# A change to a kernel

A Trainium2 kernel in raw Bass. Each change is traced through the code before it is run; then its result is given, and at the end why.

## The inputs

From the reference program:

~~~python
kernel_name = 'mk_dlrm_tower_d1_rec_r8_a99a77'
~~~

The reference program's inputs, by name, type and shape:

~~~text
dense_ctx: float32 [2048, 16]
ids: int32 [2048, 32]
tbl_0: float32 [125000, 64]
tbl_1: float32 [1000, 64]
tbl_2: float32 [1000, 64]
tbl_3: float32 [1000, 64]
tbl_4: float32 [12500, 64]
tbl_5: float32 [1250, 64]
tbl_6: float32 [12500, 64]
tbl_7: float32 [1250, 64]
tbl_8: float32 [1250, 64]
tbl_9: float32 [1000, 64]
tbl_10: float32 [1000, 64]
tbl_11: float32 [125000, 64]
tbl_12: float32 [12500, 64]
tbl_13: float32 [125000, 64]
tbl_14: float32 [12500, 64]
tbl_15: float32 [1000, 64]
tbl_16: float32 [1000, 64]
tbl_17: float32 [12500, 64]
tbl_18: float32 [12500, 64]
tbl_19: float32 [12500, 64]
tbl_20: float32 [1250, 64]
tbl_21: float32 [12500, 64]
tbl_22: float32 [1000, 64]
tbl_23: float32 [1000, 64]
tbl_24: float32 [1250, 64]
tbl_25: float32 [1000, 64]
tbl_26: float32 [1000, 64]
tbl_27: float32 [1000, 64]
tbl_28: float32 [1250, 64]
tbl_29: float32 [1250, 64]
tbl_30: float32 [1250, 64]
tbl_31: float32 [1000, 64]
W_top1: float32 [512, 512]
b_top1: float32 [512]
W_top2: float32 [512, 256]
b_top2: float32 [256]
W_top3: float32 [256, 1]
L0_rec_w: float32 [496, 64, 64]
~~~

## The kernel

This version passes the check below. Lines that stand in the diff are not repeated here, as marked.

~~~python
from contextlib import ExitStack
import concourse.bass as bass
from concourse import mybir
# ... lines 4 to 112 stand in the diff
    LOW, UP = slice(0, EMBED), slice(EMBED, P)
    with ExitStack() as stack:
        def sb(name, shape, dt=F32):
            return stack.enter_context(nc.sbuf_tensor(name, shape, dt))
        def sem(name):
            return stack.enter_context(nc.semaphore(name))
        const_sb = sb("const_sb", [P, const.shape[1]])
# ... lines 120 to 145 stand in the diff
        gathered = [sem(f"gathered{s}") for s in range(G_SLOTS)]
# ... lines 147 to 152 stand in the diff
        reduced = sem("reduced")
        z_out = sem("z_out")
# ... lines 155 to 169 stand in the diff
            pool.nop(nofuse=True)
            def gather(n, k):
                t, m = n // DUOS, DUOS - 1 - n % DUOS
# ... lines 173 to 398 stand in the diff
    from concourse.bass_utils import run_bass_kernel_spmd
    nc = bacc.Bacc("TRN2", target_bir_lowering=False, num_devices=1)
    a = {k: np.asarray(v) for k, v in inputs.items()}
    const = np.zeros((P, P + 122), np.float32)
    const[:, :P] = np.eye(P, dtype=np.float32)
    const[:EMBED, P + 30] = 1
    const[EMBED:, P + 31] = 1
# ... lines 406 to 432 stand in the diff
        "b2": a["b_top2"].reshape(HID2 // P, P).T,
        "ctx": a["dense_ctx"].T,
    }
    for f in range(FIELDS):
        arrays[f"tbl_{f}"] = a[f"tbl_{f}"]
    arrays = {f"in_{k}": np.ascontiguousarray(v) for k, v in arrays.items()}
    ap = {k: nc.dram_tensor(k, v.shape, mybir.dt.from_np(v.dtype), kind="ExternalInput").ap()
          for k, v in arrays.items()}
    out = nc.dram_tensor("out_y", (1, BATCH), mybir.dt.float32, kind="ExternalOutput").ap()
    dlrm_tower(nc, ap["in_const"], ap["in_ids"], ap["in_w"], ap["in_w1"], ap["in_w2"], ap["in_w3"], ap["in_b1"],
               ap["in_b2"], ap["in_ctx"], [ap[f"in_tbl_{f}"] for f in range(FIELDS)], out)
    r = run_bass_kernel_spmd(nc, [arrays], core_ids=[0])
    return r.results[0]["out_y"].reshape(BATCH, 1)
~~~

## The check

Each version is built for the chip and then run in the instruction-level simulator with its race detector on. The run must end, and the outputs must be finite and agree with the reference within bounds. A version can fail by a data race, a semaphore race, a deadlock, NaN or inf, wrong values, a read of memory that it has not written, or a refusal by the build. The simulator fills memory that was never written with NaN and refuses most reads of bytes that still belong to an earlier tile.

## Change 1, to the kernel above

~~~diff
--- before.py
+++ after.py
@@ -4,109 +4,169 @@
 BATCH, FIELDS, EMBED, CTX = 2048, 32, 64, 16
 HID1, HID2 = 512, 256
 P = 128
-TILE = 512
-TILES = BATCH // TILE
-SUBS = TILE // P
+FULL, HALF = 512, 256
+WIDTHS = (HALF, FULL, FULL, FULL, HALF)
+TILES = len(WIDTHS)
+FIRST_COL = [sum(WIDTHS[:t]) for t in range(TILES)]
 DUOS, QUADS = FIELDS // 2, FIELDS // 4
-HALF, BLOCK = EMBED // 2, 32
+PART, BLOCK = EMBED // 2, 32
 PAIRS = FIELDS * (FIELDS - 1) // 2
 KTILES = 4
 MLP_STEPS = HID1 // P + HID2 // P + 1
-GATHERS = 16 * 2 * SUBS
-def ahead(n):
-    return 2 if n < 10 else 3 if n < DUOS else G_SLOTS
 def pair_index(i, j):
+    i, j = min(i, j), max(i, j)
     return i * (FIELDS - 1) - i * (i - 1) // 2 + j - i - 1
-def order_pieces():
-    pieces = []
-    for m in range(DUOS - 1, 1, -1):
-        if m % 2 == 0:
-            pieces.append(("duo", m, m + 1))
-        pieces += [("low", m, q) for q in range(QUADS - 1, m // 2, -1)]
-    pieces.insert(len(pieces) - 2, ("duo", 0, 1))
-    return pieces + [("low", m, q) for q in range(QUADS - 1, 0, -1) for m in (1, 0)]
-SECOND = {"duo": "twin", "low": "high"}
-PIECES = order_pieces()
-ROUND = 4
-ROUNDS = 2 * len(PIECES) // ROUND
-UNITS = []
-for _r in range(ROUNDS):
-    _two = PIECES[2 * _r:2 * _r + 2]
-    UNITS += _two + [(SECOND[_k], _a, _b) for _k, _a, _b in _two]
-NUNIT = len(UNITS)
-def duos_of(u):
-    kind, m, q = UNITS[u]
-    return (m, q) if kind in ("duo", "twin") else (m, 2 * q, 2 * q + 1)
-def moved_of(u):
-    kind, m, q = UNITS[u]
-    return (m, q) if kind in ("duo", "twin") else (m,)
-FIRST_OF_DUO = [min(u for u in range(NUNIT) if m in duos_of(u)) for m in range(DUOS)]
-FINAL_OF_DUO = [max(u for u in range(NUNIT) if m in moved_of(u)) for m in range(DUOS)]
-FIRST_OF_QUAD = [min((u for u, (k, _, q) in enumerate(UNITS) if k == "low" and q == Q), default=-1) for Q in range(QUADS)]
-FINAL_OF_QUAD = [max((u for u, (k, _, q) in enumerate(UNITS) if k == "high" and q == Q), default=-1) for Q in range(QUADS)]
-ROUNDS_KT = ROUNDS // KTILES
+def order_groups():
+    low = []
+    for m in range(13, 1, -1):
+        low += [(m, q) for q in range(QUADS - 1, m // 2, -1)]
+    low += [(m, q) for q in range(QUADS - 1, 0, -1) for m in (1, 0)]
+    groups = [("low", low[k:k + 2]) for k in range(0, len(low), 2)]
+    for at, q in ((2, 7), (7, 5), (18, 3), (29, 1)):
+        groups.insert(at, ("star", (q, q - 1)))
+    return groups
+GROUPS = order_groups()
+NGROUP = len(GROUPS)
+SLOTS4 = 4
+def star_units(qa, qb):
+    a, b = [4 * qa + k for k in range(4)], [4 * qb + k for k in range(4)]
+    return [((a[2], (a[0], a[1])), (a[1], (a[0], a[3]))),
+            ((b[0], (b[2], b[3])), (b[1], (b[0], b[3]))),
+            ((b[2], (b[1], b[3])), (a[3], (a[0], a[2])))]
+def rounds_of(t):
+    return NGROUP if WIDTHS[t] == FULL else NGROUP // 2
+def groups_of(t, r):
+    return (r,) if WIDTHS[t] == FULL else (2 * r, 2 * r + 1)
+def steps_of(t, r):
+    if WIDTHS[t] == FULL:
+        return [(r, (p,)) for p in range(4 if GROUPS[r][0] == "low" else 3)]
+    return [(g, (j, j + 2) if GROUPS[g][0] == "low" or j == 0 else (j,)) for g in (2 * r, 2 * r + 1) for j in range(2)]
+ROUND0 = [sum(rounds_of(k) for k in range(t)) for t in range(TILES + 1)]
+ROUNDS = [(t, r) for t in range(TILES) for r in range(rounds_of(t))]
+STEP0 = [0]
+for _t, _r in ROUNDS:
+    STEP0.append(STEP0[-1] + len(steps_of(_t, _r)))
+STEPS = [(g, k) for g, (t, r) in enumerate(ROUNDS) for k in range(len(steps_of(t, r)))]
+ROUNDS_KT = 8
+Z_TILES = [rounds_of(t) // ROUNDS_KT for t in range(TILES)]
+Z0 = [sum(Z_TILES[:t]) for t in range(TILES + 1)]
+def sources(g, p):
+    kind, what = GROUPS[g]
+    if kind == "low":
+        return (what[p % 2][0],)
+    return tuple(side[0] // 2 for side in star_units(*what)[p])
+def duos_needed(g, p):
+    kind, what = GROUPS[g]
+    if kind == "low":
+        m, q = what[p % 2]
+        return (m, 2 * q, 2 * q + 1)
+    return tuple({f // 2 for s, fs in star_units(*what)[p] for f in (s, *fs)})
+def quad_of(g, p):
+    return GROUPS[g][1][p % 2][1] if GROUPS[g][0] == "low" else None
+def tile_steps(t):
+    return [(STEP0[ROUND0[t] + r] + k, g, ps) for r in range(rounds_of(t)) for k, (g, ps) in enumerate(steps_of(t, r))]
+FIRST_DUO = [[min(n for n, g, ps in tile_steps(t) if any(m in duos_needed(g, p) for p in ps)) for m in range(DUOS)] for t in range(TILES)]
+FIRST_SOURCE = [[min(n for n, g, ps in tile_steps(t) if any(m in sources(g, p) for p in ps)) for m in range(DUOS)] for t in range(TILES)]
+FINAL_DUO = [[max(n for n, g, ps in tile_steps(t) for p in ps if m in (sources(g, p) if GROUPS[g][0] == "low" else duos_needed(g, p)))
+              for m in range(DUOS)] for t in range(TILES)]
+FIRST_QUAD = [[min((n for n, g, ps in tile_steps(t) if any(quad_of(g, p) == q for p in ps)), default=-1) for q in range(QUADS)] for t in range(TILES)]
+FINAL_QUAD = [[max((n for n, g, ps in tile_steps(t) if any(quad_of(g, p) == q for p in ps)), default=-1) for q in range(QUADS)] for t in range(TILES)]
+STAR_GROUP = {what[0]: g for g, (kind, what) in enumerate(GROUPS) if kind == "star"}
+FINAL_STAR = [{q: max(n for n, g, ps in tile_steps(t) if g == STAR_GROUP[q]) for q in STAR_GROUP} for t in range(TILES)]
 W_SLOTS, W_PART = 64, 8
 W_PARTS = W_SLOTS // W_PART
+PARTS_TILE = NGROUP * SLOTS4 // W_PART
 MAIN = 3
-P_SLOTS = 16
+P_ROUNDS = 4
 PAST = 3
-LAG = 4
-E_SLOTS = 8
+E_SLOTS, MIX_SLOTS = 8, 4
 Q_SLOTS = 8
 G_SLOTS = 6
-FULL = [r for r in range(ROUNDS) if all(PIECES[2 * r + h][0] == "low" for h in range(2))]
-FOLDS = [(t, r) for t in range(TILES) for r in FULL if (t == TILES - 1 or r not in (9, 17, 25, 29)) and (t < TILES - 1 or r < ROUNDS - 3)]
-POOL_GATHERS = 4
-def z_row(u, x, n):
-    r, p = divmod(u, ROUND)
-    kt, rr = divmod(r, ROUNDS_KT)
-    return kt * P + 32 * (2 * (p % 2) + x) + 4 * rr + n + (2 if UNITS[u][0] == "twin" else 0)
-def w1_rows():
-    rows, ctx = [0] * (KTILES * P), 0
-    for u, (kind, m, q) in enumerate(UNITS):
-        for x in range(2):
-            for n in range(4 if kind in ("low", "high") else 2):
-                if kind == "twin" and n == x:
-                    rows[z_row(u, x, n)] = PAIRS + ctx
+def foldable(t, r):
+    return all(GROUPS[g][0] == "low" for g in groups_of(t, r))
+UNFOLDED = {0: range(16), 1: range(14), 2: (6, 14, 22, 28), 3: (6, 14, 22, 28), 4: range(13, 16)}
+FOLDS = [(t, r) for t, r in ROUNDS if foldable(t, r) and r not in UNFOLDED[t]]
+def z_place(t, g):
+    if WIDTHS[t] == FULL:
+        return g // ROUNDS_KT, g % ROUNDS_KT, g // ROUNDS_KT
+    k, rr = divmod(g // 2, ROUNDS_KT)
+    return k, rr, 2 * k + g % 2
+def z_row(rr, p, x, n, star):
+    return 32 * (2 * (p % 2) + x) + 4 * rr + n + (2 if star and p >= 2 else 0)
+def w1_rows(t):
+    rows = [0] * (KTILES * P)
+    ctx = 0
+    for g, (kind, what) in enumerate(GROUPS):
+        _, rr, kt = z_place(t, g)
+        if kind == "low":
+            for p, (m, q) in enumerate(what):
+                for x in range(2):
+                    for n in range(4):
+                        rows[kt * P + z_row(rr, p, x, n, False)] = pair_index(2 * m + x, 4 * q + n)
+        else:
+            for p, unit in enumerate(star_units(*what)):
+                for x, (s, fs) in enumerate(unit):
+                    for n, f in enumerate(fs):
+                        rows[kt * P + z_row(rr, p, x, n, True)] = pair_index(s, f)
+            for x in range(2):
+                for n in range(2):
+                    rows[kt * P + z_row(rr, 3, x, n, True)] = PAIRS + ctx
                     ctx += 1
-                elif kind == "twin":
-                    k = q if x == 0 else m
-                    rows[z_row(u, x, n)] = pair_index(2 * k, 2 * k + 1)
-                else:
-                    rows[z_row(u, x, n)] = pair_index(2 * m + x, 2 * q + n if kind == "duo" else 4 * q + n)
     return rows
-W1_ROWS = w1_rows()
-CTX_ROWS = [[(z % P, W1_ROWS[z] - PAIRS) for z in range(kt * P, kt * P + P) if W1_ROWS[z] >= PAIRS] for kt in range(KTILES)]
-DUO_ROUNDS = (-9, -7, -5, -3, -1, 1, 3, 5, 7, 9, 11, 13, 15, 17, 19, 21)
-MLP_ROUNDS = (6, 10, 14, 18, 22, 26, 30)
+STARS = [g for g in range(NGROUP) if GROUPS[g][0] == "star"]
+DUO_AT = {1: (-4, -2, -1, 0, 0, 2, 3, 4, 7, 9, 11, 13, 15, 17, 19, 21), 2: (-8, -6, -4, -2, 0, 2, 3, 4, 6, 8, 10, 12, 14, 16, 18, 20),
+          3: (-8, -6, -4, -2, 0, 2, 3, 4, 6, 8, 10, 12, 14, 16, 18, 20), 4: (-8, -7, -6, -5, -4, -3, -2, -1, 0, 2, 3, 4, 6, 7, 8, 9)}
+MIX_LEAD = 3
+MLP_AT = {1: (5, 9, 13, 17, 21, 25, 29), 2: (5, 9, 13, 17, 21, 25, 29), 3: (5, 9, 13, 17, 21, 25, 29), 4: (4, 5, 6, 8, 10, 11, 12)}
 def order_events():
     due = {}
+    def put(n, event):
+        due.setdefault(n, []).append(event)
     for t in range(TILES):
-        for j, r in enumerate(DUO_ROUNDS):
+        at = {}
+        for j in range(DUOS):
             m = DUOS - 1 - j
-            at = t * NUNIT + ROUND * r if t else min(FIRST_OF_DUO[m] - (j > 6), ROUND * (r + 1) if j > 12 else NUNIT)
-            due.setdefault(at, []).append(("duo", t, m))
+            n = max(FIRST_DUO[t][m] - 1, 0) if t == 0 else min(STEP0[ROUND0[t] + DUO_AT[t][j]], FIRST_DUO[t][m])
+            at[m] = max(n, at.get(m + 1, 0))
+            put(at[m], ("duo", t, m))
+        for q in range(QUADS - 1, -1, -1):
+            g = STAR_GROUP[q if q % 2 else q + 1]
+            star = g if WIDTHS[t] == FULL else g // 2
+            lead = (2 if WIDTHS[t] == FULL else 0) + q % 2
+            put(max(STEP0[max(ROUND0[t] + star - lead, 0)], at[2 * q]), ("mix", t, q))
         if t:
-            for n, r in enumerate(MLP_ROUNDS):
-                due.setdefault(t * NUNIT + ROUND * r, []).append(("mlp", t - 1, n))
+            for n, r in enumerate(MLP_AT[t]):
+                put(STEP0[ROUND0[t] + r], ("mlp", t - 1, n))
     ev = []
-    for t in range(TILES):
-        for u in range(NUNIT):
-            ev += due.get(t * NUNIT + u, [])
-            ev.append(("unit", t, u))
-            if u % ROUND == LAG - 1:
-                r = t * ROUNDS + u // ROUND - PAST
-                if r >= 0:
-                    ev.append(("reduce", r // ROUNDS, r % ROUNDS))
-                    if r % ROUNDS_KT == ROUNDS_KT - 1:
-                        ev.append(("z", r // ROUNDS, r % ROUNDS // ROUNDS_KT))
-    ev += [("reduce", TILES - 1, ROUNDS - k) for k in range(PAST, 0, -1)] + [("z", TILES - 1, KTILES - 1)]
+    for G, (t, r) in enumerate(ROUNDS):
+        for k in range(len(steps_of(t, r))):
+            ev += due.get(STEP0[G] + k, [])
+            ev.append(("step", G, k))
+        ev.append(("end", G, 0))
+        if G >= PAST:
+            ev.append(("reduce", G - PAST, 0))
+            pt, pr = ROUNDS[G - PAST]
+            if pr % ROUNDS_KT == ROUNDS_KT - 1:
+                ev.append(("z", pt, pr // ROUNDS_KT))
+    ev += [("reduce", len(ROUNDS) - k, 0) for k in range(PAST, 0, -1)] + [("z", TILES - 1, Z_TILES[-1] - 1)]
     return ev + [("mlp", TILES - 1, n) for n in range(MLP_STEPS)]
 EVENTS = order_events()
-EVICTED = {}
+EVICTED, MIXED = {}, {}
 for _e in EVENTS:
     if _e[0] in ("duo", "mlp"):
         EVICTED[_e] = len(EVICTED) + 1
+    elif _e[0] == "mix":
+        MIXED[_e] = len(MIXED) + 1
+def duo_number(t, m):
+    return DUOS * t + DUOS - 1 - m
+def gathers(t):
+    return 2 * WIDTHS[t] // P
+GATHERED = {}
+_count = [0] * G_SLOTS
+for _n in range(TILES * DUOS):
+    _count[_n % G_SLOTS] += 16 * gathers(_n // DUOS)
+    GATHERED[_n] = _count[_n % G_SLOTS]
+LEAD_GATHERS = 30
 def dlrm_tower(nc, const, ids, wsrc, w1, w2, w3, b1, b2, ctx_t, tables, out):
     F32, I32 = mybir.dt.float32, mybir.dt.int32
     ALU, ACT = mybir.AluOpType, mybir.ActivationFunctionType
@@ -120,26 +180,26 @@
         ident = const_sb[:, 0:P]
         sel_duo = const_sb[:, P:P + 62]
         sel_quad = const_sb[:, P + 62:P + 122]
-        idx = sb("idx", [P, TILES, FIELDS * SUBS], I32)
-        emb = sb("emb", [P, G_SLOTS, SUBS, P])
-        e_t = sb("e_t", [P, E_SLOTS, TILE])
-        quad_t = sb("quad_t", [P, Q_SLOTS, 2, TILE])
+        idx = sb("idx", [P, BATCH // P, FIELDS], I32)
+        emb = sb("emb", [P, G_SLOTS, FULL // P, P])
+        e_t = sb("e_t", [P, E_SLOTS + MIX_SLOTS, FULL])
+        quad_t = sb("quad_t", [P, Q_SLOTS, 2, FULL])
         w_sb = sb("w_sb", [P, W_SLOTS, P])
-        prod = sb("prod", [P, 2 * P_SLOTS, TILE])
-        y_sb = sb("y_sb", [1, TILE])
-        z_sb = sb("z_sb", [P, 2, KTILES, TILE])
-        h1 = sb("h1", [P, HID1 // P, TILE])
-        h2 = sb("h2", [P, HID2 // P, TILE])
+        prod = sb("prod", [P, 8 * P_ROUNDS, FULL])
+        z_sb = sb("z_sb", [P, 2, KTILES, FULL])
+        h1 = sb("h1", [P, HID1 // P, FULL])
+        h2 = sb("h2", [P, HID2 // P, FULL])
         w1_sb = sb("w1_sb", [P, KTILES, HID1])
         w2_sb = sb("w2_sb", [P, HID1 // P, HID2])
         w3_sb = sb("w3_sb", [P, HID2 // P])
         b1_sb = sb("b1_sb", [P, HID1 // P])
         b2_sb = sb("b2_sb", [P, HID2 // P])
-        main_ps = stack.enter_context(nc.psum_tensor("main_ps", [P, 2 * MAIN, TILE], F32))
-        z_ps = stack.enter_context(nc.psum_tensor("z_ps", [P, TILE], F32))
-        x_ps = stack.enter_context(nc.psum_tensor("x_ps", [P, TILE], F32))
+        main_ps = stack.enter_context(nc.psum_tensor("main_ps", [P, 2 * MAIN, FULL], F32))
+        z_ps = stack.enter_context(nc.psum_tensor("z_ps", [P, FULL], F32))
+        x_ps = stack.enter_context(nc.psum_tensor("x_ps", [P, FULL], F32))
         const_in = sem("const_in")
         mlp_in = sem("mlp_in")
+        w1_in = sem("w1_in")
         ctx_in = sem("ctx_in")
         idx_in = [sem("idx_first"), sem("idx_rest")]
         w_in = [sem(f"w_in{k}") for k in range(W_PARTS)]
@@ -147,6 +207,7 @@
         transposed = sem("transposed")
         kept = sem("kept")
         evicted = sem("evicted")
+        mixed = sem("mixed")
         mains = sem("mains")
         products = sem("products")
         dma_folded = [sem(f"dma_folded{k}") for k in range(4)]
@@ -155,15 +216,31 @@
         mlp_ps = sem("mlp_ps")
         y_out = sem("y_out")
         block = stack.enter_context(nc.Block())
-        def duo_number(t, m):
-            return DUOS * t + DUOS - 1 - m
-        def e_duo(t, m, n=1):
-            s = duo_number(t, m) % E_SLOTS
-            return e_t[:, s:s + n, :]
+        def e_place(t, m):
+            j = DUOS - 1 - m
+            return (j % E_SLOTS, 0) if WIDTHS[t] == FULL else (j // 2, HALF * (j % 2))
+        def e_duo(t, m):
+            s, c = e_place(t, m)
+            return e_t[:, s, c:c + WIDTHS[t]]
+        def mix(t, k):
+            return e_t[:, E_SLOTS + k, 0:WIDTHS[t]]
+        def two_of_e(t, first, second):
+            (s0, c0), (s1, c1) = first, second
+            flat = e_t[:, :, :].rearrange("p s n -> p (s n)")
+            a, b = s0 * FULL + c0, s1 * FULL + c1
+            return bass.AP(e_t, a, [list(flat.ap[0]), [b - a, 2], [1, WIDTHS[t]]])
+        def star_operand(t, qa, qb, p):
+            if p == 0:
+                return two_of_e(t, e_place(t, 2 * qa), (E_SLOTS, 0))
+            if p == 1:
+                return two_of_e(t, e_place(t, 2 * qb + 1), (E_SLOTS + 1, 0))
+            return two_of_e(t, (E_SLOTS + 2, 0), (E_SLOTS + 3, 0))
         def quad_slot(t, q):
             return ((QUADS - 1) * t + QUADS - 1 - q) % Q_SLOTS
         def mlp_bank(t, n):
-            return main_ps[:, n, :] if t == TILES - 1 and n < 2 * MAIN else x_ps[:, :]
+            return main_ps[:, n, 0:WIDTHS[t]] if t == TILES - 1 and n < 2 * MAIN else x_ps[:, 0:WIDTHS[t]]
+        def prod_tile(G, p, x):
+            return 8 * (G % P_ROUNDS) + 2 * p + x
         @block.gpsimd
         def _(pool):
             pool.wait_ge(idx_in[0], 16)
@@ -173,226 +250,300 @@
                 if n == DUOS and k == 0:
                     pool.wait_ge(idx_in[1], 16)
                     pool.nop(nofuse=True)
-                if n >= ahead(n) and k == 0:
-                    pool.wait_ge(transposed, n - ahead(n) + 1)
+                if n >= G_SLOTS and k == 0:
+                    pool.wait_ge(transposed, n - G_SLOTS + 1)
                     pool.nop(nofuse=True)
-                odd, s = divmod(k, SUBS)
-                f = 2 * m + odd
+                odd, s = divmod(k, WIDTHS[t] // P)
+                f, row = 2 * m + odd, FIRST_COL[t] // P + s
                 pool.indirect_dma_start(
                     out=emb[:, n % G_SLOTS, s, odd * EMBED:(odd + 1) * EMBED], out_offset=None,
-                    in_=tables[f], in_offset=bass.IndirectOffsetOnAxis(
-                        ap=idx[:, t, f * SUBS + s:f * SUBS + s + 1], axis=0),
+                    in_=tables[f], in_offset=bass.IndirectOffsetOnAxis(ap=idx[:, row, f:f + 1], axis=0),
                 ).then_inc(gathered[n % G_SLOTS], 16)
-            def fold(t, r):
-                n = FOLDS.index((t, r))
-                s = 2 * ((NUNIT * t + ROUND * r) % P_SLOTS)
-                pool.wait_ge(products, NUNIT * t + ROUND * (r + 1))
+            def fold(G):
+                n = FOLDS.index(ROUNDS[G])
+                s = prod_tile(G, 0, 0)
+                pool.wait_ge(products, STEP0[G + 1])
                 pool.nop(nofuse=True)
                 pool.dma_start(prod[:, s:s + 4, :].rearrange("p a n -> p (a n)"), prod[:, s + 4:s + 8, :].rearrange("p a n -> p (a n)"),
                                accum_op=ALU.add).then_inc(dma_folded[n % 4], 16)
-            todo = [(n, k) for n in range(TILES * DUOS) for k in range(2 * SUBS)]
-            seen = 0
-            for kind, t, n in EVENTS:
+            todo = [(n, k) for n in range(TILES * DUOS) for k in range(gathers(n // DUOS))]
+            total, seen = len(todo), 0
+            for kind, a, b in EVENTS:
                 if kind == "duo":
-                    seen = duo_number(t, n) + 1
-                elif kind == "unit" and n % ROUND == ROUND - 1:
-                    paced = t > 0 or n > 10 * ROUND
-                    room = len([g for g in todo if g[0] < seen + ahead(g[0])])
-                    for _ in range(min(room, POOL_GATHERS) if paced else room):
+                    seen = duo_number(a, b) + 1
+                elif kind == "end":
+                    goal = min(total, LEAD_GATHERS + 4 * (a + 1))
+                    while total - len(todo) < goal and todo[0][0] < seen + G_SLOTS:
                         gather(*todo.pop(0))
-                    if (t, n // ROUND) in FOLDS:
-                        fold(t, n // ROUND)
-                    elif paced:
-                        pool.wait_ge(products, NUNIT * t + n + 1)
-                        pool.nop(nofuse=True)
+                    if ROUNDS[a] in FOLDS:
+                        fold(a)
             for s in range(G_SLOTS):
-                pool.wait_ge(gathered[s], GATHERS * (TILES * DUOS // G_SLOTS))
+                pool.wait_ge(gathered[s], max(GATHERED[n] for n in range(TILES * DUOS) if n % G_SLOTS == s))
         @block.sync
         def _(sp):
-            sp.dma_start(idx[:, 0, :], ids[:, 0, :]).then_inc(idx_in[0], 16)
+            rows0 = WIDTHS[0] // P
+            sp.dma_start(idx[:, 0:rows0, :], ids[:, 0:rows0, :]).then_inc(idx_in[0], 16)
             sp.dma_start(const_sb[:, :], const).then_inc(const_in, 16)
             def load_weights(n):
                 if n >= W_PARTS:
-                    sp.wait_ge(mains, W_PART * (n - W_PARTS + 1))
-                a, s = W_PART * n % NUNIT, W_PART * (n % W_PARTS)
+                    t, k = divmod(n - W_PARTS, PARTS_TILE)
+                    last = ROUND0[t] + (2 * k + 1 if WIDTHS[t] == FULL else k)
+                    sp.wait_ge(mains, STEP0[last + 1])
+                a, s = W_PART * (n % PARTS_TILE), W_PART * (n % W_PARTS)
                 sp.dma_start(w_sb[:, s:s + W_PART, :], wsrc[:, a:a + W_PART, :]).then_inc(w_in[n % W_PARTS], 16)
             load_weights(0)
-            sp.wait_ge(gathered[0], GATHERS)
+            sp.wait_ge(gathered[0], GATHERED[0])
             for n in range(1, W_PARTS):
                 load_weights(n)
-            sp.dma_start(idx[:, 1:, :], ids[:, 1:, :]).then_inc(idx_in[1], 16)
-            for dst, src in ((w1_sb, w1), (w2_sb, w2)):
-                sp.dma_start(dst[:, :, :], src).then_inc(mlp_in, 16)
+            sp.dma_start(idx[:, rows0:, :], ids[:, rows0:, :]).then_inc(idx_in[1], 16)
+            def load_w1(t):
+                sp.dma_start(w1_sb[:, :, :], w1[int(WIDTHS[t] == FULL)]).then_inc(w1_in, 16)
+            load_w1(0)
+            sp.dma_start(w2_sb[:, :, :], w2).then_inc(mlp_in, 16)
             for dst, src in ((w3_sb, w3), (b1_sb, b1), (b2_sb, b2)):
                 sp.dma_start(dst[:, :], src).then_inc(mlp_in, 16)
-            for kind, t, n in EVENTS:
-                if kind == "unit" and n % W_PART == W_PART - 1 and NUNIT * t + n + W_SLOTS < NUNIT * TILES:
-                    load_weights((NUNIT * t + n) // W_PART + W_PARTS)
+            for kind, a, b in EVENTS:
+                if kind == "end":
+                    t, r = ROUNDS[a]
+                    done, each = (r + 1, 2) if WIDTHS[t] == FULL else (r + 1, 1)
+                    n = PARTS_TILE * t + done // each - 1 + W_PARTS
+                    if done % each == 0 and n < PARTS_TILE * TILES:
+                        load_weights(n)
                 elif kind == "z":
-                    if CTX_ROWS[n]:
-                        sp.wait_ge(z_out, KTILES * t + n + 1)
-                    for row, f in CTX_ROWS[n]:
-                        sp.dma_start(z_sb[row:row + 1, t % 2, n, :], ctx_t[f:f + 1, t * TILE:(t + 1) * TILE]).then_inc(ctx_in, 16)
-                elif kind == "mlp" and n == MLP_STEPS - 1:
-                    sp.wait_ge(evicted, EVICTED["mlp", t, n])
-                    sp.dma_start(out[:, t * TILE:(t + 1) * TILE], y_sb[:, :]).then_inc(y_out, 16)
+                    for i, g in enumerate(STARS):
+                        k, rr, _ = z_place(a, g)
+                        if k != b:
+                            continue
+                        sp.wait_ge(z_out, Z0[a] + k + 1)
+                        c = 0 if WIDTHS[a] == FULL else HALF * (g % 2)
+                        for x in range(2):
+                            row, f = z_row(rr, 3, x, 0, True), 4 * i + 2 * x
+                            sp.dma_start(z_sb[row:row + 2, a % 2, k, c:c + WIDTHS[a]],
+                                         ctx_t[f:f + 2, FIRST_COL[a]:FIRST_COL[a] + WIDTHS[a]]).then_inc(ctx_in, 16)
+                elif kind == "mlp":
+                    if b == HID1 // P and a + 1 < TILES and WIDTHS[a + 1] != WIDTHS[a]:
+                        sp.wait_ge(mlp_ps, MLP_STEPS * a + HID1 // P)
+                        load_w1(a + 1)
+                    if b == MLP_STEPS - 1:
+                        sp.wait_ge(evicted, EVICTED["mlp", a, b])
+                        sp.dma_start(out[:, FIRST_COL[a]:FIRST_COL[a] + WIDTHS[a]], h1[0:1, 0, 0:WIDTHS[a]]).then_inc(y_out, 16)
             sp.wait_ge(y_out, 16 * TILES)
         @block.tensor
         def _(pe):
             def transpose_duo(t, m):
                 n = duo_number(t, m)
-                pe.wait_ge(gathered[n % G_SLOTS], GATHERS * (n // G_SLOTS + 1))
+                pe.wait_ge(gathered[n % G_SLOTS], GATHERED[n])
                 before = EVICTED["duo", t, m] - 1
                 if before:
                     pe.wait_ge(evicted, before)
-                for s in range(SUBS):
+                for s in range(WIDTHS[t] // P):
                     last = nc.tensor.transpose(x_ps[:, s * P:(s + 1) * P], emb[:, n % G_SLOTS, s, :], ident)
                 last.then_inc(transposed, 1)
-            def main_products(t, u):
-                kind, m, q = UNITS[u]
-                for d in range(DUOS):
-                    if FIRST_OF_DUO[d] == u:
+            def main_products(G, k):
+                t, r = ROUNDS[G]
+                n = STEP0[G] + k
+                g, ps = steps_of(t, r)[k]
+                for d in range(DUOS - 1, -1, -1):
+                    if FIRST_SOURCE[t][d] == n:
                         if d > 1:
                             pe.wait_ge(kept, (DUOS - 2) * t + DUOS - d)
                         else:
                             pe.wait_ge(evicted, EVICTED["duo", t, d])
-                if u % W_PART == 0:
-                    n = (NUNIT * t + u) // W_PART
-                    pe.wait_ge(w_in[n % W_PARTS], 16 * (n // W_PARTS + 1))
-                done = NUNIT * t + u - MAIN + 1
-                if done > 0:
-                    pe.wait_ge(products, done)
-                slot = 2 * ((NUNIT * t + u) % MAIN)
-                even, odd = (e_duo(t, m + 1), e_duo(t, m)) if kind == "twin" else (e_duo(t, m), e_duo(t, m))
-                nc.tensor.matmul(main_ps[:, slot, :], w_sb[LOW, u % W_SLOTS, :], even[LOW, 0, :], start=True, stop=True)
-                nc.tensor.matmul(main_ps[:, slot + 1, :], w_sb[UP, u % W_SLOTS, :], odd[UP, 0, :], start=True, stop=True)\
-                  .then_inc(mains, 1)
-            def reduce_round(t, r):
-                kt = r // ROUNDS_KT
-                if r % ROUNDS_KT == 0 and KTILES * t + kt > 0:
-                    pe.wait_ge(z_out, KTILES * t + kt)
-                pe.wait_ge(products, NUNIT * t + ROUND * (r + 1))
-                whole = (t, r) not in FOLDS
-                if not whole:
+                if g % 2 == 0 and ps[0] == 0:
+                    part = PARTS_TILE * t + g // 2
+                    pe.wait_ge(w_in[part % W_PARTS], 16 * (part // W_PARTS + 1))
+                if n >= MAIN:
+                    pe.wait_ge(products, n - MAIN + 1)
+                slot = 2 * (n % MAIN)
+                for h, p in enumerate(ps):
+                    kind, what = GROUPS[g]
+                    u = (NGROUP * SLOTS4 * t + SLOTS4 * g + p) % W_SLOTS
+                    if kind == "low":
+                        low = up = what[p % 2][0]
+                    else:
+                        low, up = (side[0] // 2 for side in star_units(*what)[p])
+                    c = slice(HALF * h, HALF * h + WIDTHS[t])
+                    nc.tensor.matmul(main_ps[:, slot, c], w_sb[LOW, u, :], e_duo(t, low)[LOW, :], start=True, stop=True)
+                    last = nc.tensor.matmul(main_ps[:, slot + 1, c], w_sb[UP, u, :], e_duo(t, up)[UP, :], start=True, stop=True)
+                last.then_inc(mains, 1)
+            def reduce_round(G):
+                t, r = ROUNDS[G]
+                k, rr = divmod(r, ROUNDS_KT)
+                if rr == 0 and Z0[t] + k > 0:
+                    pe.wait_ge(z_out, Z0[t] + k)
+                pe.wait_ge(products, STEP0[G + 1])
+                folded = (t, r) in FOLDS
+                if folded:
                     n = FOLDS.index((t, r))
                     pe.wait_ge(dma_folded[n % 4], 16 * (n // 4 + 1))
-                rr = r % ROUNDS_KT
-                for p in range(ROUND if whole else 2):
-                    kind, slot = UNITS[ROUND * r + p][0], 2 * ((NUNIT * t + ROUND * r + p) % P_SLOTS)
-                    for x in range(2):
-                        g = 2 * (p % 2) + x
-                        if kind in ("low", "high"):
-                            lhs = sel_quad[:, 28 - 4 * rr:60 - 4 * rr]
-                        else:
-                            s = 2 * rr + (kind == "twin")
-                            lhs = sel_duo[:, 30 - 2 * s:62 - 2 * s]
-                        last = nc.tensor.matmul(z_ps[32 * g:32 * g + 32, :], lhs, prod[:, slot + x, :], start=(rr == 0 and p < 2),
-                                                stop=(rr == ROUNDS_KT - 1 and p >= 2 * whole))
+                kinds = [GROUPS[g][0] for g in groups_of(t, r)]
+                if len(set(kinds)) == 1:
+                    spans = [(kinds[0], slice(0, FULL))]
+                else:
+                    spans = [(kind, slice(HALF * c, HALF * c + HALF)) for c, kind in enumerate(kinds)]
+                todo = []
+                for p in range(2 if folded else 4):
+                    for kind, c in spans:
+                        if kind == "low" or p < 3:
+                            todo += [(p, x, kind, c) for x in range(2)]
+                for i, (p, x, kind, c) in enumerate(todo):
+                    q = 2 * (p % 2) + x
+                    if kind == "low":
+                        lhs = sel_quad[:, 28 - 4 * rr:60 - 4 * rr]
+                    else:
+                        s = 2 * rr + (p >= 2)
+                        lhs = sel_duo[:, 30 - 2 * s:62 - 2 * s]
+                    final = not any(2 * (pp % 2) + xx == q for pp, xx, _, _ in todo[i + 1:])
+                    last = nc.tensor.matmul(z_ps[32 * q:32 * q + 32, c], lhs, prod[:, prod_tile(G, p, x), c],
+                                            start=(rr == 0 and p < 2), stop=(rr == ROUNDS_KT - 1 and final))
                 last.then_inc(reduced, 1)
             def mlp(t, n):
                 bank = mlp_bank(t, n)
+                width = WIDTHS[t]
                 if t == 0 and n == 0:
-                    pe.wait_ge(mlp_in, 5 * 16)
+                    pe.wait_ge(mlp_in, 4 * 16)
                 if n == 0:
-                    pe.wait_ge(ctx_in, 16 * CTX * (t + 1))
+                    pe.wait_ge(w1_in, 16 * (1 + sum(WIDTHS[k + 1] != WIDTHS[k] for k in range(t))))
+                    pe.wait_ge(ctx_in, 16 * 2 * len(STARS) * (t + 1))
                 pe.wait_ge(evicted, EVICTED["mlp", t, 0] - 1 if t == TILES - 1 and n else EVICTED["mlp", t, n] - 1)
                 if t == TILES - 1:
-                    pe.wait_ge(products, NUNIT * TILES)
-                if n < HID1 // P:
-                    w, x, m = w1_sb, z_sb[:, t % 2], n
-                elif n < MLP_STEPS - 1:
-                    w, x, m = w2_sb, h1, n - HID1 // P
-                else:
-                    w, x, m = w3_sb, h2, 0
-                depth = HID2 // P if x is h2 else KTILES
+                    pe.wait_ge(products, STEP0[-1])
+                depth = HID2 // P if n == MLP_STEPS - 1 else KTILES
                 for k in range(depth):
-                    if n == 0 and k in (0, KTILES - 1):
-                        pe.wait_ge(z_out, KTILES * (t + 1) - (k == 0))
-                    if n == HID1 // P:
-                        pe.wait_ge(evicted, EVICTED["mlp", t, k])
-                    if x is h2:
+                    if n < HID1 // P:
+                        if n == 0 and k == 0:
+                            pe.wait_ge(z_out, Z0[t + 1])
+                        if width == FULL:
+                            rhs = z_sb[:, t % 2, k, :]
+                        else:
+                            rhs = z_sb[:, t % 2, k // 2, HALF * (k % 2):HALF * (k % 2) + HALF]
+                        lhs, dst = w1_sb[:, k, n * P:(n + 1) * P], bank
+                    elif n < MLP_STEPS - 1:
+                        m = n - HID1 // P
+                        if m == 0:
+                            pe.wait_ge(evicted, EVICTED["mlp", t, k])
+                        lhs, rhs, dst = w2_sb[:, k, m * P:(m + 1) * P], h1[:, k, 0:width], bank
+                    else:
                         pe.wait_ge(evicted, EVICTED["mlp", t, HID1 // P + k])
-                        lhs, dst = w3_sb[:, k:k + 1], bank[0:1, :]
-                    else:
-                        lhs, dst = w[:, k, m * P:(m + 1) * P], bank[:, :]
-                    last = nc.tensor.matmul(dst, lhs, x[:, k, :], start=(k == 0), stop=(k == depth - 1))
+                        lhs, rhs, dst = w3_sb[:, k:k + 1], h2[:, k, 0:width], bank[0:1, :]
+                    last = nc.tensor.matmul(dst, lhs, rhs, start=(k == 0), stop=(k == depth - 1))
                 last.then_inc(mlp_ps, 1)
             pe.wait_ge(const_in, 16)
-            for kind, t, n in EVENTS:
+            for kind, a, b in EVENTS:
                 if kind == "duo":
-                    transpose_duo(t, n)
-                elif kind == "unit":
-                    main_products(t, n)
+                    transpose_duo(a, b)
+                elif kind == "step":
+                    main_products(a, b)
                 elif kind == "reduce":
-                    reduce_round(t, n)
+                    reduce_round(a)
                 elif kind == "mlp":
-                    mlp(t, n)
+                    mlp(a, b)
         @block.vector
         def _(dve):
-            for t in range(TILES):
-                for u, (kind, m, q) in enumerate(UNITS):
-                    n = NUNIT * t + u
-                    dve.wait_ge(mains, n + 1)
-                    if n >= P_SLOTS:
-                        dve.wait_ge(reduced, (n - P_SLOTS) // ROUND + 1)
-                    if kind == "twin":
-                        e_q = e_duo(t, q, 2)
-                    elif kind == "duo":
-                        e_q = e_duo(t, q).to_broadcast([P, 2, TILE])
-                    else:
-                        h = int(kind == "high")
-                        if FIRST_OF_QUAD[q] == u:
-                            dve.wait_ge(evicted, EVICTED["duo", t, 2 * q])
-                        e_q = quad_t[:, quad_slot(t, q), h:h + 1, :].to_broadcast([P, 2, TILE])
-                    slot, s = 2 * (n % MAIN), 2 * (n % P_SLOTS)
-                    nc.vector.tensor_tensor(prod[:, s:s + 2, :], main_ps[:, slot:slot + 2, :], e_q, ALU.mult)\
-                      .then_inc(products, 1)
+            for n, (G, k) in enumerate(STEPS):
+                t, r = ROUNDS[G]
+                g, ps = steps_of(t, r)[k]
+                kind, what = GROUPS[g]
+                dve.wait_ge(mains, n + 1)
+                if k == 0 and G >= P_ROUNDS:
+                    dve.wait_ge(reduced, G - P_ROUNDS + 1)
+                slot, j = 2 * (n % MAIN), ps[0] % 2
+                if kind == "star":
+                    if ps[0] == 0:
+                        dve.wait_ge(mixed, MIXED["mix", t, what[1]])
+                    for h, p in enumerate(ps):
+                        c = slice(HALF * (g % 2), HALF * (g % 2) + HALF) if WIDTHS[t] == HALF else slice(0, FULL)
+                        a = prod_tile(G, p, 0)
+                        ins = nc.vector.tensor_tensor(prod[:, a:a + 2, c], main_ps[:, slot:slot + 2, HALF * h:HALF * h + WIDTHS[t]],
+                                                      star_operand(t, *what, p), ALU.mult)
+                elif WIDTHS[t] == FULL:
+                    m, q = what[j]
+                    if FIRST_QUAD[t][q] == n:
+                        dve.wait_ge(evicted, EVICTED["duo", t, 2 * q])
+                    h, a = ps[0] // 2, prod_tile(G, ps[0], 0)
+                    ins = nc.vector.tensor_tensor(prod[:, a:a + 2, :], main_ps[:, slot:slot + 2, :],
+                                                  quad_t[:, quad_slot(t, q), h:h + 1, :].to_broadcast([P, 2, FULL]), ALU.mult)
+                else:
+                    m, q = what[j]
+                    if FIRST_QUAD[t][q] == n:
+                        dve.wait_ge(evicted, EVICTED["duo", t, 2 * q])
+                    s, c = prod_tile(G, 0, 0), HALF * (g % 2)
+                    to = prod[:, s:s + 8, c:c + HALF].rearrange("p (h j x) n -> p j x h n", h=2, j=2)[:, j, :, :, :]
+                    e_q = quad_t[:, quad_slot(t, q), :, 0:HALF].unsqueeze(1).to_broadcast([P, 2, 2, HALF])
+                    ins = nc.vector.tensor_tensor(to, main_ps[:, slot:slot + 2, :].rearrange("p x (h n) -> p x h n", h=2), e_q, ALU.mult)
+                ins.then_inc(products, 1)
         @block.scalar
         def _(act):
             def keep_duo(t, m):
+                width = WIDTHS[t]
                 act.wait_ge(transposed, duo_number(t, m) + 1)
-                past = duo_number(t, m) - E_SLOTS
-                if past >= 0:
-                    act.wait_ge(products, NUNIT * (past // DUOS) + FINAL_OF_DUO[DUOS - 1 - past % DUOS] + 1)
-                last = nc.scalar.activation(e_duo(t, m)[:, 0, :], x_ps[:, :], ACT.Copy)
+                j = DUOS - 1 - m
+                if width == FULL and j >= E_SLOTS:
+                    act.wait_ge(products, FINAL_DUO[t][m + E_SLOTS] + 1)
+                elif t:
+                    slot = e_place(t, m)[0]
+                    before = (slot + E_SLOTS,) if WIDTHS[t - 1] == FULL else (2 * slot, 2 * slot + 1)
+                    act.wait_ge(products, max(FINAL_DUO[t - 1][DUOS - 1 - b] for b in before) + 1)
+                last = nc.scalar.activation(e_duo(t, m), x_ps[:, 0:width], ACT.Copy)
                 q = m // 2
                 if q > 0:
                     last.then_inc(kept, 1)
                     gone, r = divmod((QUADS - 1) * t + QUADS - 1 - q - Q_SLOTS, QUADS - 1)
                     if gone >= 0 and m % 2:
-                        act.wait_ge(products, NUNIT * gone + FINAL_OF_QUAD[QUADS - 1 - r] + 1)
+                        act.wait_ge(products, FINAL_QUAD[gone][QUADS - 1 - r] + 1)
                     for h in range(2):
                         for x in range(2):
-                            rows, to = EMBED * x + HALF * h, EMBED * (m % 2) + BLOCK * x
-                            last = nc.scalar.activation(quad_t[to:to + BLOCK, quad_slot(t, q), h, :], x_ps[rows:rows + HALF, :], ACT.Copy)
+                            rows, to = EMBED * x + PART * h, EMBED * (m % 2) + BLOCK * x
+                            last = nc.scalar.activation(quad_t[to:to + BLOCK, quad_slot(t, q), h, 0:width], x_ps[rows:rows + PART, 0:width], ACT.Copy)
                 last.then_inc(evicted, 1)
-            def z_tile(t, kt):
-                act.wait_ge(reduced, ROUNDS * t + ROUNDS_KT * (kt + 1))
-                if kt == 0 and t > 1:
+            def mix_quad(t, q):
+                first, pair = q % 2 == 1, q if q % 2 else q + 1
+                act.wait_ge(evicted, EVICTED["duo", t, 2 * q])
+                if pair < QUADS - 1:
+                    act.wait_ge(products, FINAL_STAR[t][pair + 2] + 1)
+                elif t:
+                    act.wait_ge(products, FINAL_STAR[t - 1][1] + 1)
+                a, b = e_duo(t, 2 * q), e_duo(t, 2 * q + 1)
+                one, other = (mix(t, 0), mix(t, 3)) if first else (mix(t, 1), mix(t, 2))
+                nc.scalar.activation(one[LOW, :], a[LOW, :], ACT.Copy)
+                nc.scalar.activation(one[UP, :], b[UP, :], ACT.Copy)
+                if first:
+                    nc.scalar.activation(other[LOW, :], a[LOW, :], ACT.Copy)
+                    last = nc.scalar.activation(other[UP, :], b[LOW, :], ACT.Copy)
+                else:
+                    nc.scalar.activation(other[LOW, :], a[UP, :], ACT.Copy)
+                    last = nc.scalar.activation(other[UP, :], b[UP, :], ACT.Copy)
+                last.then_inc(mixed, 1)
+            def z_tile(t, k):
+                act.wait_ge(reduced, ROUND0[t] + ROUNDS_KT * (k + 1))
+                if k == 0 and t > 1:
                     act.wait_ge(mlp_ps, MLP_STEPS * (t - 2) + HID1 // P)
-                nc.scalar.activation(z_sb[:, t % 2, kt, :], z_ps[:, :], ACT.Copy).then_inc(z_out, 1)
+                nc.scalar.activation(z_sb[:, t % 2, k, :], z_ps[:, :], ACT.Copy).then_inc(z_out, 1)
             def mlp(t, n):
+                width = WIDTHS[t]
                 if t == 0 and n == 0:
-                    act.wait_ge(mlp_in, 5 * 16)
+                    act.wait_ge(mlp_in, 4 * 16)
+                if t > 0 and n == 0:
+                    act.wait_ge(y_out, 16 * t)
                 act.wait_ge(mlp_ps, MLP_STEPS * t + n + 1)
                 bank = mlp_bank(t, n)
                 if n < HID1 // P:
-                    ins = nc.scalar.activation(h1[:, n, :], bank[:, :], ACT.Relu, bias=b1_sb[:, n:n + 1])
+                    ins = nc.scalar.activation(h1[:, n, 0:width], bank, ACT.Relu, bias=b1_sb[:, n:n + 1])
                 elif n < MLP_STEPS - 1:
                     m = n - HID1 // P
-                    ins = nc.scalar.activation(h2[:, m, :], bank[:, :], ACT.Relu, bias=b2_sb[:, m:m + 1])
+                    ins = nc.scalar.activation(h2[:, m, 0:width], bank, ACT.Relu, bias=b2_sb[:, m:m + 1])
                 else:
-                    if t > 0:
-                        act.wait_ge(y_out, 16 * t)
-                    ins = nc.scalar.activation(y_sb[:, :], bank[0:1, :], ACT.Copy)
+                    ins = nc.scalar.activation(h1[0:1, 0, 0:width], bank[0:1, :], ACT.Copy)
                 ins.then_inc(evicted, 1)
-            for kind, t, n in EVENTS:
+            for kind, a, b in EVENTS:
                 if kind == "duo":
-                    keep_duo(t, n)
+                    keep_duo(a, b)
+                elif kind == "mix":
+                    mix_quad(a, b)
                 elif kind == "z":
-                    z_tile(t, n)
+                    z_tile(a, b)
                 elif kind == "mlp":
-                    mlp(t, n)
+                    mlp(a, b)
 def kernel(**inputs):
     import numpy as np
     import concourse.bacc as bacc
@@ -406,27 +557,28 @@
     for n in range(4):
         const[BLOCK * n:BLOCK * n + BLOCK, P + 62 + 28 + n] = 1
     pair = a["L0_rec_w"]
-    w = np.zeros((P, NUNIT, P), np.float32)
-    for u, (kind, m, q) in enumerate(UNITS):
-        for x in range(2):
-            rows = slice(EMBED * x, EMBED * x + EMBED)
-            if kind == "duo":
-                for n in range(2):
-                    w[rows, u, EMBED * n:EMBED * n + EMBED] = pair[pair_index(2 * m + x, 2 * q + n)]
-            elif kind == "twin":
-                if x == 0:
-                    w[rows, u, EMBED:] = pair[pair_index(2 * q, 2 * q + 1)]
-                else:
-                    w[rows, u, :EMBED] = pair[pair_index(2 * m, 2 * m + 1)].T
-            else:
-                h = HALF * (kind == "high")
-                for n in range(4):
-                    w[rows, u, BLOCK * n:BLOCK * n + BLOCK] = pair[pair_index(2 * m + x, 4 * q + n)][:, h:h + HALF]
+    def between(s, f):
+        return pair[pair_index(s, f)] if s < f else pair[pair_index(s, f)].T
+    w = np.zeros((P, NGROUP * SLOTS4, P), np.float32)
+    for g, (kind, what) in enumerate(GROUPS):
+        if kind == "low":
+            for p in range(4):
+                (m, q), h = what[p % 2], PART * (p // 2)
+                for x in range(2):
+                    for n in range(4):
+                        w[EMBED * x:EMBED * x + EMBED, SLOTS4 * g + p, BLOCK * n:BLOCK * n + BLOCK] = between(2 * m + x, 4 * q + n)[:, h:h + PART]
+        else:
+            for p, unit in enumerate(star_units(*what)):
+                for x, (s, fs) in enumerate(unit):
+                    for n, f in enumerate(fs):
+                        w[EMBED * x:EMBED * x + EMBED, SLOTS4 * g + p, EMBED * n:EMBED * n + EMBED] = between(s, f)
+    w1 = np.stack([a["W_top1"][w1_rows(WIDTHS.index(width)) if width in WIDTHS else slice(None)].reshape(KTILES, P, HID1).transpose(1, 0, 2)
+                   for width in (HALF, FULL)])
     arrays = {
         "const": const,
-        "ids": a["ids"].reshape(TILES, SUBS, P, FIELDS).transpose(2, 0, 3, 1).reshape(P, TILES, FIELDS * SUBS),
+        "ids": a["ids"].reshape(BATCH // P, P, FIELDS).transpose(1, 0, 2),
         "w": w,
-        "w1": a["W_top1"][W1_ROWS].reshape(KTILES, P, HID1).transpose(1, 0, 2),
+        "w1": w1,
         "w2": a["W_top2"].reshape(HID1 // P, P, HID2).transpose(1, 0, 2),
         "w3": a["W_top3"].reshape(HID2 // P, P).T,
         "b1": a["b_top1"].reshape(HID1 // P, P).T,
~~~

### Trace

1. Hunks in order. Module level: tile widths become (256,512,512,512,256), groups and "star" units replace rounds of units, and new event and gather counts appear. Allocations: `e_t` gains 4 mix slots, `y_sb` goes, `w1_in` and `mixed` are added. Helpers: `e_place`, `two_of_e`, `star_operand`. Pool: gathers are paced by a `goal`, and `fold(G)` waits on `products`. Sync: `load_w1`, ctx rows in pairs, output from `h1`. PE: half-bank matmuls and `spans` in the reduce. DVE: three forms of product. ACT: `mix_quad`, last MLP row into `h1`. Host: `w`, `w1`, `ids` relaid.

2. SBUF space, bytes per partition: const 1000, idx 2048, emb 12288, e_t 24576, quad_t 32768, w_sb 32768, prod 65536, z_sb 16384, h1 8192, h2 4096, w1 8192, w2 4096, small 32. The sum is 211976 against about 212800 (about 208 KiB, the usable size the Trainium skill gives for SBUF). About 800 bytes remain, so it fits unless padding is large. PSUM is 6 + 1 + 1 banks, unchanged.

3. Group count. The low list has 1+1+2+2+3+3+4+4+5+5+6+6 = 42 entries plus 14, so 56, giving 28 groups. Four stars inserted at 2, 7, 18, 29 give NGROUP = 32. Rounds are 16, 32, 32, 32, 16, so ROUND0 = 0, 16, 48, 80, 112, 128.

4. Does a `start` in a mixed half-tile round clear bits of the other half of `z_ps`? The Trainium skill's PSUM page says `first_mm` clears the whole bank on the quadrants written. `start=(rr == 0 and p < 2)`. Mixed rounds of a half tile are r = 1, 3, 9, 14, so rr = 1, 3, 1, 6. None is 0, and each rr = 0 round is one span of 512 columns. The accumulation holds.

5. Star rows: p = 2 uses s = 2*rr+1, so its output rows are 4rr+2 and 4rr+3, which agrees with `z_row(..., star and p >= 2)`. The star's p = 3 product is never written, and `kind == "low" or p < 3` keeps it from being read. The ctx rows stand in its place, 2 DMAs per star, 4 stars, matching `16 * 2 * len(STARS) * (t + 1)`.

6. `h1[0:1, 0, ...]` as the output staging row: the layer-2 matmuls that read h1 precede `mlp_ps` of step 6, and ACT's next write is behind `act.wait_ge(y_out, 16 * t)`. `w1_in` counts 16, 32, 32, 32, 48 with loads at t = 0, 1, 4, and each reload waits for `MLP_STEPS * a + HID1 // P`. Both are ordered.

7. Mix slots: `mix_quad` waits for `evicted` of duo 2q (2q+1 is evicted earlier) and for `FINAL_STAR` of the previous star; DVE waits for `MIXED`. The slots of e_t are guarded by `FINAL_DUO`, where star duos count through `duos_needed`. In the half-to-full change slot j held duos 2j and 2j+1, and both are in `before`. Nothing is open here.

8. Pool pacing. At each "end" event of round a:
`goal = min(total, LEAD_GATHERS + 4 * (a + 1))`, then
`while total - len(todo) < goal and todo[0][0] < seen + G_SLOTS`, then `fold(a)` if the round is in FOLDS. `fold` does `pool.wait_ge(products, STEP0[G + 1])`. Question: when Pool blocks in a fold, has it issued every gather that PE needs to reach that product count?

9. Numbers. `gathers(t)` is 4 for the half tiles and 8 for the full ones. Total: 64 + 3*128 + 64 = 512. Tile 0 takes gathers 1 to 64, and duo j of tile 1 is complete at 64 + 8(j+1).
Tile 0: `UNFOLDED[0]` is range(16), so Pool never blocks on products there; it only waits on `transposed` inside `gather`, and PE can proceed because the needed gathers are issued as later end events are walked. At a = 15 the goal is 30 + 64 = 94.

10. First fold. `UNFOLDED[1]` is range(14); round 14 of tile 1 is group 14, which is low, so (1, 14) is the first entry of FOLDS and G = 16 + 14 = 30. At a = 30 the goal is 30 + 4*31 = 154. The earlier goals are smaller, so Pool has issued at most 154 gathers when it enters `fold(30)`. Less 64, that is 90 of tile 1: duos j = 0 to 10 whole (88) and 2 of the 8 gathers of j = 11.

11. What PE needs. `DUO_AT[1]` by index: -4, -2, -1, 0, 0, 2, 3, 4, 7, 9, 11, 13, 15, ... so j = 11 is m = 4, placed at `min(STEP0[16 + 13], FIRST_DUO[1][4])`, and the `max` with at[5] adds at most STEP0[27]. Event ("duo", 1, 4) therefore stands no later than the start of round 13, ahead of the steps of rounds 13 and 14.
On PE, `transpose_duo(1, 4)` has n = 16 + 11 = 27, slot 27 % 6 = 3. The count for slot 3 comes from n = 3, 9, 15 (4 gathers each) and 21, 27 (8 each): GATHERED[27] = 16 * 28 = 448. With only 2 of the last 8 issued the semaphore reaches at most 16 * 22 = 352.

12. Could the seen limit or another path supply the missing six? At end 30 `seen` is at least 28, so `seen + G_SLOTS` is 34 or more and does not bind; the goal of 154 alone stops the loop. Gathers are issued only from the Pool block, in program order. Later gathers stand behind `fold(30)`.

13. The ring closes: Pool at `pool.wait_ge(products, STEP0[31])` needs DVE's products of round 30; DVE needs `mains` of those steps; PE, in program order, is held at `pe.wait_ge(gathered[3], 448)` before round 29's steps; those six gathers wait behind Pool's fold. Products stop below STEP0[31]. The 154 against 160 does not depend on timing.

14. Does the wait after `pool.nop(nofuse=True)` in fold merely gate a later DMA? `pool.wait_ge` sits on Pool's own stream ahead of both the fold and every later gather, so it holds them all.

15. Weighing. Space, PSUM bits, mix slots, staging row and ctx counts all closed. The stall in the middle of tile 1 is met on every schedule: 154 gathers are issued where the transpose of the twelfth duo needs 160. The `bass.AP` built by hand in `two_of_e` stays inside e_t with positive step, since mix slots lie above the duo slots. The forecast is a deadlock.

Verdict before the run: it deadlocks (chance of passing: 6 in 100).

### Result

The version deadlocked.

~~~text
DeadlockException: Deadlock detected!
simulate(): machine quiescent with 5 timeline(s) still parked — deadlock:
  Core 0: PE waits for PL, PL waits for DVE, DVE waits for PE.
  Core 0: PE is stuck at I-3119 (EventSemaphore, just before kernel.py:340): gathered3 (Sem117) is 352 and must be >= 448. PL I-567 (DMACopy, kernel.py:258) would add 16, but comes 3 instructions after I-563, where PL is stuck; 61 more instructions would add to it.
  Core 0: PL is stuck at I-563 (EventSemaphore, just before kernel.py:267): products (Sem125) is 114 and must be >= 122. DVE I-5986 (TensorTensor, kernel.py:464) would add 1, but comes 1 instruction after I-5985, where DVE is stuck; 385 more instructions would add to it.
  Core 0: DVE is stuck at I-5985 (EventSemaphore, just before kernel.py:464): mains (Sem124) is 114 and must be >= 115. PE I-3131 (Matmult, kernel.py:367) would add 1, but comes 10 instructions after I-3119, where PE is stuck; 385 more instructions would add to it.
  Core 0: SP is stuck at I-2050 (DMACopy, kernel.py:293): mains (Sem124) is 114 and must be >= 118. PE I-3131 (Matmult, kernel.py:367) would add 1, but comes 10 instructions after I-3119, where PE is stuck; 385 more instructions would add to it.
  Core 0: ACT is stuck at I-7151 (EventSemaphore, just before kernel.py:487): transposed (Sem120) is 27 and must be >= 28. PE I-3123 (Matmult, kernel.py:340) would add 1, but comes 4 instructions after I-3119, where PE is stuck; 52 more instructions would add to it.
~~~

## Trying a fix

Steps 8 to 13 found this. PL I-563 is `fold(30)`, waiting for products 122 = `STEP0[31]`; PE I-3119 is the transpose of duo 27, with gathered3 at 352 = 16 * 22 of the required 448 = 16 * 28. Only `goal` withholds the six gathers, so the loop condition is what needs repair.

~~~diff
--- before.py
+++ after.py
@@ -274,5 +274,5 @@
                 elif kind == "end":
                     goal = min(total, LEAD_GATHERS + 4 * (a + 1))
-                    while total - len(todo) < goal and todo[0][0] < seen + G_SLOTS:
+                    while todo and (todo[0][0] < seen or total - len(todo) < goal and todo[0][0] < seen + G_SLOTS):
                         gather(*todo.pop(0))
                     if ROUNDS[a] in FOLDS:
~~~

Every duo whose event stands before an end is now gathered before that round's fold, whatever the goal says. Each added gather waits only for the transpose six duos earlier, which also stands before that end, so no new ring forms. Slots and semaphore totals stay as they were. The ACT waits on `products`, recounted for all tiles, point backwards in event order. A fault in values or a race behind the first stall remains the main risk. Chance of passing: 82 in 100.

The patched version passed the check.

The run confirms that putting an ended round's duos before its fold ends the stall, and that no second fault follows in the simulator; the patched version was not run on a chip. The patch cures the fault. It gives up a strict `goal`: when Pool reaches `fold(30)` it has issued 160 gathers, six more than the goal of 154; the last of them go out at end 29, after the event of duo 27. The same condition serves every later fold, so no other place needs mending. Other values of `LEAD_GATHERS` were not run.

## Why change 1 failed

The rule is that a wait in Pool's stream holds every gather after it, so whatever the awaited product count needs must be issued first. It comes from the stream's program order and applies on every schedule. A chip would hang as well: the Trainium skill's page on hangs names unsatisfiable semaphore waits as a cause.

Before the change the fold also waited on products, but from tile 1 on duos stood two rounds apart, with up to four gathers a round, matching eight per duo.

The trace in hindsight. The forecast was right, by the real cause. Steps 10, 11 and 13 decided it, and the passing run of the patched version, which alters only the loop condition of step 8, bears them out.

Two clauses are false. The first, step 9: "it only waits on `transposed` inside `gather`". Pool also waits on `idx_in[0]` at its start and on `idx_in[1]` at n == DUOS. Neither takes part in the ring. The second, step 14: "the wait after `pool.nop(nofuse=True)`". In `fold` the wait on `products` stands before the nop; the step's conclusion holds all the same.

Recounted and sound: 211976 bytes, NGROUP 32, mixed rounds 1, 3, 9, 14, total 512. Steps 4 to 7 closed other risks, which the deadlocked run could not test past its stall; the patched version ran to the end with correct values and no race reported, which agrees with them.

To carry over. When a change paces a producer's issues by a running goal and puts a blocking wait on downstream progress in the same stream, compare, at each such wait, the count issued with the count the consumer needs to reach the awaited value.
